# Attention operand layout: score contraction padded to a 64-row half, value product widened to 32 output rows per head, and the row-sum, inverse and output DMAs moved to match

A Trainium2 kernel in raw Bass, reviewed for correctness before it was run.

## The reference

~~~python
import numpy as np
import jax
import jax.numpy as jnp
def _softmax(x, axis=-1):
    return jax.nn.softmax(x, axis=axis)
def _gelu(x):
    return jax.nn.gelu(x, approximate=True)
def _silu(x):
    return jax.nn.silu(x)
def _sigmoid(x):
    return jax.nn.sigmoid(x)
def _layernorm(x, axis=-1, eps=1e-05):
    m = jnp.mean(x, axis=axis, keepdims=True)
    v = jnp.var(x, axis=axis, keepdims=True)
    return (x - m) / jnp.sqrt(v + eps)
def _scatter_add(tgt, idx, src, axis=0):
    return tgt.at[idx].add(src)
def _segment_sum(src, seg, n):
    return jax.ops.segment_sum(src, seg, n)
kernel_name = 'mk_seq_postln_d1_jaxref_r4_96a1fb'
def setup_inputs(seed: int=0):
    np.random.seed(seed)
    _w = jnp.asarray
    def _L0_attn_setup():
        import jax, jax.numpy as jnp
        import numpy as np
        B, T, D, H = (4, 512, 256, 16)
        HD = D // H
        NEG = -np.finfo(np.float32).max
        key = jax.random.key(seed)
        ks = jax.random.split(key, 9)
        s = 1.0 / np.sqrt(D)
        return {'x': jax.random.normal(ks[0], (B, T, D), jnp.float32), 'wq': jax.random.normal(ks[1], (D, D), jnp.float32) * s, 'bq': jax.random.normal(ks[2], (D,), jnp.float32) * 0.02, 'wk': jax.random.normal(ks[3], (D, D), jnp.float32) * s, 'bk': jax.random.normal(ks[4], (D,), jnp.float32) * 0.02, 'wv': jax.random.normal(ks[5], (D, D), jnp.float32) * s, 'bv': jax.random.normal(ks[6], (D,), jnp.float32) * 0.02, 'wo': jax.random.normal(ks[7], (D, D), jnp.float32) * s, 'bo': jax.random.normal(ks[8], (D,), jnp.float32) * 0.02}
    _L0_attn_in = _L0_attn_setup()
    def _L0_ffn_setup():
        import jax, jax.numpy as jnp
        import numpy as np
        D_MODEL = 256
        D_FF = 1024
        NUM_EXPERTS = 8
        B, N = (16, 256)
        key = jax.random.key(seed)
        ks = jax.random.split(key, 7)
        s_in = 1.0 / np.sqrt(D_MODEL)
        s_ff = 1.0 / np.sqrt(D_FF)
        return {'x': jax.random.normal(ks[0], (B, N, D_MODEL), dtype=jnp.float32), 'Wr': jax.random.uniform(ks[1], (D_MODEL, NUM_EXPERTS), jnp.float32, -s_in, s_in), 'br': jax.random.uniform(ks[2], (NUM_EXPERTS,), jnp.float32, -s_in, s_in), 'W1': jax.random.uniform(ks[3], (NUM_EXPERTS, D_MODEL, D_FF), jnp.float32, -s_in, s_in), 'b1': jax.random.uniform(ks[4], (NUM_EXPERTS, D_FF), jnp.float32, -s_in, s_in), 'W2': jax.random.uniform(ks[5], (NUM_EXPERTS, D_FF, D_MODEL), jnp.float32, -s_ff, s_ff), 'b2': jax.random.uniform(ks[6], (NUM_EXPERTS, D_MODEL), jnp.float32, -s_ff, s_ff)}
    _L0_ffn_in = _L0_ffn_setup()
    _d = {'L0_attn_x': _L0_attn_in['x'], 'L0_attn_wq': _L0_attn_in['wq'], 'L0_attn_bq': _L0_attn_in['bq'], 'L0_attn_wk': _L0_attn_in['wk'], 'L0_attn_bk': _L0_attn_in['bk'], 'L0_attn_wv': _L0_attn_in['wv'], 'L0_attn_bv': _L0_attn_in['bv'], 'L0_attn_wo': _L0_attn_in['wo'], 'L0_attn_bo': _L0_attn_in['bo'], 'L0_ffn_Wr': _L0_ffn_in['Wr'], 'L0_ffn_br': _L0_ffn_in['br'], 'L0_ffn_W1': _L0_ffn_in['W1'], 'L0_ffn_b1': _L0_ffn_in['b1'], 'L0_ffn_W2': _L0_ffn_in['W2'], 'L0_ffn_b2': _L0_ffn_in['b2']}
    _x0 = _d['L0_attn_x']
    _d['L0_attn_x'] = jax.random.normal(jax.random.fold_in(jax.random.key(seed), 1), (4, 1024, 256), dtype=_x0.dtype)
    del _x0
    return _d
def reference(L0_attn_x, L0_attn_wq, L0_attn_bq, L0_attn_wk, L0_attn_bk, L0_attn_wv, L0_attn_bv, L0_attn_wo, L0_attn_bo, L0_ffn_Wr, L0_ffn_br, L0_ffn_W1, L0_ffn_b1, L0_ffn_W2, L0_ffn_b2):
    def _L0_attn_ref(x, wq, bq, wk, bk, wv, bv, wo, bo):
        import jax, jax.numpy as jnp
        import numpy as np
        B, T, D, H = (4, 512, 256, 16)
        HD = D // H
        NEG = -np.finfo(np.float32).max
        b, t, d = x.shape
        def proj(w, bias):
            y = x @ w + bias
            return y.reshape(b, t, H, HD).transpose(0, 2, 1, 3)
        q = proj(wq, bq)
        k = proj(wk, bk)
        v = proj(wv, bv)
        scale = 1.0 / np.sqrt(HD).astype(np.float32)
        scores = jnp.einsum('bhqd,bhkd->bhqk', q, k) * scale
        mask = jnp.triu(jnp.full((t, t), NEG, jnp.float32), k=1)
        attn = jax.nn.softmax(scores + mask, axis=-1)
        out = jnp.einsum('bhqk,bhkd->bhqd', attn, v)
        out = out.transpose(0, 2, 1, 3).reshape(b, t, d)
        return out @ wo + bo
    def _L0_ffn_ref(x, Wr, br, W1, b1, W2, b2):
        import jax, jax.numpy as jnp
        import numpy as np
        D_MODEL = 256
        D_FF = 1024
        NUM_EXPERTS = 8
        B, N = (16, 256)
        scores = jnp.einsum('bh,he->be', x.mean(axis=1), Wr) + br
        top1 = jnp.argmax(scores, axis=-1)
        w1 = W1[top1]
        c1 = b1[top1]
        w2 = W2[top1]
        c2 = b2[top1]
        h = jax.nn.relu(jnp.einsum('bnh,bhf->bnf', x, w1) + c1[:, None, :])
        out = jnp.einsum('bnf,bfh->bnh', h, w2) + c2[:, None, :]
        return out
    x = L0_attn_x
    x = _layernorm(x + _L0_attn_ref(x, L0_attn_wq, L0_attn_bq, L0_attn_wk, L0_attn_bk, L0_attn_wv, L0_attn_bv, L0_attn_wo, L0_attn_bo), axis=-1)
    x = _layernorm(x + _L0_ffn_ref(x, L0_ffn_Wr, L0_ffn_br, L0_ffn_W1, L0_ffn_b1, L0_ffn_W2, L0_ffn_b2), axis=-1)
    return x
_drawn_inputs = setup_inputs
def setup_inputs(seed=0):
    import zlib
    import numpy as np
    out = dict(_drawn_inputs(seed))
    spreads = {}
    factors = {'L0_attn_bq': 8.0,
     'L0_attn_bk': 64.0,
     'L0_attn_bo': 2.962,
     'L0_ffn_b1': 4.001,
     'L0_ffn_b2': 3.171,
     'L0_attn_bv': 2.737}
    for name, (base, spread) in spreads.items():
        noise = np.random.default_rng([zlib.crc32(name.encode()), seed]).standard_normal(out[name].shape)
        drawn = base * np.exp(spread * noise) if base else spread * noise
        out[name] = jnp.asarray(drawn.astype(out[name].dtype))
    for name, factor in factors.items():
        out[name] = (out[name] * factor).astype(out[name].dtype)
    return out
~~~

## The kernel before

This version passed the check below.

Parts that the change does not touch are left out, as marked.

~~~python
from contextlib import ExitStack
import concourse.bass as bass
from concourse import mybir
F32 = mybir.dt.float32
F32R = mybir.dt.float32r
BF16 = mybir.dt.bfloat16
U32 = mybir.dt.uint32
ALU = mybir.AluOpType
ACT = mybir.ActivationFunctionType
AX_X = mybir.AxisListType.X
P = 128
HALF = P // 2
HD = 16
ROW = 32
G = 4
BANK = 512
PARTS = 2
EPS = 1e-5
MASKED = -3.0e38
DMA_DONE = 16
B, T, D, F, E = 4, 1024, 256, 1024, 8
C, M, FC = T // P, D // P, F // P
GROUPS = 4
PAIRS = 2
HALVES = 2
QUARTERS = 4
CHUNKS = 8
LAST = B * GROUPS
QT = BANK // 2
ROWS2 = 2 * HD
ROWS = 3 * HD
ROWS_EXP = ROWS + PARTS
EXP_UNITS = [
    [(0, 0, 4, 0)], [(1, 1, 3, 0), (3, 3, 1, 3)], [(2, 2, 2, 0), (6, 6, 2, 2)],
    [(0, 4, 4, 0)], [(1, 4, 4, 0)], [(2, 4, 4, 0)], [(3, 4, 4, 0)], [(4, 4, 4, 0)], [(5, 5, 3, 0), (7, 7, 1, 3)],
]
MAX_UNITS = [
    [(4, 0, 4, 0)], [(5, 0, 4, 0)], [(6, 0, 4, 0)], [(7, 0, 4, 0)],
    [(3, 0, 3, 0), (5, 4, 1, 3)], [(2, 0, 2, 0), (6, 4, 2, 2)], [(1, 0, 1, 0), (7, 4, 3, 1)],
    [(0, 0, 1, 0), (3, 3, 1, 1), (2, 2, 1, 2), (1, 1, 1, 3)], [(4, 4, 1, 0), (5, 5, 1, 1), (6, 6, 1, 2), (7, 7, 1, 3)],
]
UNITS = len(EXP_UNITS)
SLOTS = UNITS * G
DIAGONALS = [sum(j == q0 for j, q0, _, _ in unit) for unit in EXP_UNITS]
V_NEEDED = [max(j for j, *_ in unit) // 2 for unit in EXP_UNITS]
MAX_DIAGONALS = [7, 8]
MAX_DIAGONAL = [u in MAX_DIAGONALS for u in range(UNITS)]
CELLS = 8
CELL_ROWS = [0, 4, 3, 5, 2, 6, 1, 7]
FIRST_CELL = [8, 25, 42, 59, 21, 38, 55, 4, 15]
VALUES = [(0, [0], 0), (1, [0, 1], 0), (2, [0], 0), (3, [0], 1), (2, [1], 1), (4, [0], 1), (5, [0], 1), (6, [0], 1),
          (7, [0], 1), (8, [0, 1], 1)]
LAST_OF_HALF = [2, 9]
LAST_VALUE = [max(v for v, (u, _, _) in enumerate(VALUES) if u == tile) for tile in range(UNITS)]
MAX_ORDER = [0, 7, 1, 2, 8, 3, 4, 5, 6]
O_BANKS = 1
BANKS = 7
MAX_CAP = 3
EXP_CAP = 3
DENSE_CAP = 3
P_RING = 8
HIDDEN_RING = 2
LONE_MAX = 300
LONE_EXP = 300
NEVER = 10 ** 9
def max_tiles(half):
    return [(c, u) for c in range(half, G, 2) for u in MAX_ORDER]
class Plan:
    PE_TAIL, SIGNAL, SWITCH = 250, 80, 100
# ... lines 70 to 127 left out
PIECES = {"qk": (4, 432), "v": (4, 432), "bo": (2, 432), "rowturn": (1, 130), "wo": (4, 432), "sum": (1, 1800),
          "route": (1, 60), "turn": (1, 440), "ffn1": (2, 720), "ffn2": (8, 720)}
EMPTIES = {"qk": "parts", "v": "v_store", "bo": "add_bv", "rowturn": "negate", "wo": "ln_sum", "sum": "mean",
# ... lines 131 to 286 left out
class Array:
    SWITCH, SLACK = 100, 120
# ... lines 289 to 398 left out
def post_ln_layer(nc, x, xT, wq, wk, wv, bqkT, bvT, wo, bo, wr, br, w1, b1T, w2, b2, out):
# ... lines 400 to 402 left out
    with ExitStack() as ctx:
        def sb(name, shape, dt=F32):
            return ctx.enter_context(nc.sbuf_tensor(name, shape, dt))
        def ps(name, cols=BANK):
            return ctx.enter_context(nc.psum_tensor(name, [P, cols], F32))
        def sem(name):
            return ctx.enter_context(nc.semaphore(name))
# ... lines 410 to 426 left out
        row_max = sb("row_max", [P, G, C])
        neg_max = sb("neg_max", [G * C, PARTS, P], F32R)
        prob = [sb(f"prob{i}", [P, BANK]) for i in range(P_RING)]
        o_sb = [sb(f"o_sb{i}", [P, T]) for i in range(2)]
        sums = sb("sums", [P, G * T // P])
        inv_wide = sb("inv_wide", [P, T])
        attn = sb("attn", [P, PAIRS, T])
        x1 = [sb(f"x1_{i}", [P, C, D]) for i in range(2)]
        x1T_hi, x1T_lo = (sb(n, [P, M, QT], F32R) for n in ("x1T_hi", "x1T_lo"))
# ... lines 436 to 447 left out
        bank = [ps(f"bank{i}") for i in range(BANKS)]
        o_ps = [ps(f"o_ps{i}") for i in range(O_BANKS)]
        s_const_raw, s_const, s_rows_open = sem("s_const_raw"), sem("s_const"), sem("s_rows_open")
        s_qk_load, s_load, s_xT, s_bias = sem("s_qk_load"), sem("s_load"), sem("s_xT"), sem("s_bias")
        s_x = [sem(f"s_x{i}") for i in range(2)]
        s_w_load = [sem(f"s_w_load{i}") for i in range(4)]
        s_fill = [[sem(f"s_fill{i}_{c}") for c in range(G)] for i in range(3)]
        s_maxrow = [sem(f"s_maxrow{i}") for i in range(3)]
        s_sums, s_inv, s_spread = (sem(n) for n in ("s_sums", "s_inv", "s_spread"))
        s_attn = [sem(f"s_attn{i}") for i in range(2)]
        s_out = [sem(f"s_out{i}") for i in range(2)]
        s_max_scored, s_exp_scored, s_pv, s_dense = (sem(n) for n in ("s_max_scored", "s_exp_scored", "s_pv", "s_dense"))
# ... lines 460 to 468 left out
        CONSTANTS = 4
        HEADS_DONE = G * DMA_DONE
        QK_LOADS = 3 * DMA_DONE
        LOADS = 6 * DMA_DONE
        FILL = 4 * DMA_DONE
        MAXROW = 2 * PARTS * DMA_DONE
# ... lines 475 to 497 left out
                return s_score, plan.nth("pick", *unit)
            if kind == "turn":
                return s_x1T_lo, plan.nth("x1T_lo", *unit)
            return s_relu, plan.nth("relu", *unit)
        block = ctx.enter_context(nc.Block())
        @block.tensor
        def _(pe):
            TE = nc.tensor
            def claim(key):
                if plan.before[key] is not None:
                    taken, value = emptied(plan.before[key])
                    pe.wait_ge(taken, value)
                return bank[plan.bank[key]]
            def score(maximum, exp):
                m_pieces, e_pieces = [], []
                if maximum is not None:
                    g, c, u = maximum
                    slot, low = g % 3, HALF * (c % 2)
                    mq, mk = (a[slot][low:low + ROWS, c // 2, :] for a in (stack_q, stack_k))
                    m_pieces = MAX_UNITS[u]
                    pe.wait_ge(s_fill[slot][c], FILL * (g // 3 + 1))
                    m_to = claim(("max", *maximum))
                if exp is not None:
                    h, n = exp
                    slot, low, c = h % 3, HALF * (n % G % 2), n % G
                    eq, ek = (a[slot][low:low + ROWS_EXP, c // 2, :] for a in (stack_q, stack_k))
                    e_pieces = EXP_UNITS[n // G]
                    if n == 0:
                        pe.wait_ge(s_maxrow[slot], MAXROW * (h // 3 + 1))
                    e_to = claim(("exp", *exp))
                for s in range(max(len(m_pieces), len(e_pieces))):
                    for i, k0, count, at in m_pieces[s:s + 1]:
                        mm = TE.matmul(m_to[:, at * P:(at + count) * P], mq[:, i * P:(i + 1) * P],
                                       mk[:, k0 * P:(k0 + count) * P], start=True, stop=True)
                        if s == len(m_pieces) - 1:
                            mm.then_inc(s_max_scored, 1)
                    for j, q0, count, at in e_pieces[s:s + 1]:
                        mm = TE.matmul(e_to[:, at * P:(at + count) * P], ek[:, j * P:(j + 1) * P],
                                       eq[:, q0 * P:(q0 + count) * P], start=True, stop=True)
                        if s == len(e_pieces) - 1:
                            mm.then_inc(s_exp_scored, 1)
            def values(g, v):
                b, r, e = g // GROUPS, (g % GROUPS) // 2, g % 2
                u, pieces, half = VALUES[v]
                tile, to = g * SLOTS + u * G, o_ps[(2 * g + half) % O_BANKS]
                for i in range(V_NEEDED[u] + 1):
                    pe.wait_ge(s_v, plan.nth("v_store", b, i))
                older = 2 * g + half - O_BANKS
                if v in (0, 3) and older >= 0:
                    pe.wait_ge(s_o, plan.nth("o_store", older // 2, older % 2))
                for s, piece in enumerate(pieces):
                    j, q0, count, at = EXP_UNITS[u][piece]
                    col = (q0 - half * C // 2) * P
                    for c in range(G):
                        if s == 0 and DIAGONALS[u]:
                            pe.wait_ge(s_cut, plan.nth("cut", g, u * G + c))
                        elif s == 0:
                            pe.wait_ge(s_exp, plan.nth("prob", g, u * G + c))
                        mm = TE.matmul(to[ROW * c:ROW * c + HD + 1, col:col + count * P],
                                       v_ones[:, j, r * G + c, e * HD:(e + 1) * HD + 1],
                                       prob[(tile + c) % P_RING][:, at * P:(at + count) * P],
                                       start=(v in (0, 3)), stop=(v in (2, 9) and s == len(pieces) - 1))
                mm.then_inc(s_pv, 1)
            def dense_piece(n, piece):
                key = array.units[n]
                kind, *unit = key
                to = claim(key) if piece == 0 else bank[plan.bank[key]]
                if kind == "qk":
                    p, which, half = unit
                    if piece == 0:
                        pe.wait_ge(s_qk_load, QK_LOADS)
                        pe.wait_ge(s_xT, DMA_DONE * (p // PAIRS + 1))
                    i, j, m = piece // M, piece % M, p % PAIRS
                    tok = slice(half * BANK + i * QT, half * BANK + (i + 1) * QT)
                    mm = TE.matmul(to[:, i * QT:(i + 1) * QT], (wq_sb, wk_sb)[which][:, j, m * P:(m + 1) * P],
                                   xT_sb[:, j, tok], start=(j == 0), stop=(j == M - 1))
                    if piece == 3:
                        mm.then_inc(s_dense, 1)
                elif kind == "v":
                    b, t2 = unit
                    if piece == 0:
                        pe.wait_ge(s_load, LOADS)
                        pe.wait_ge(s_xT, DMA_DONE * (b + 1))
                    i, j = piece // M, piece % M
                    tok = (2 * t2 + i) * P
                    mm = TE.matmul(to[:, i * D:(i + 1) * D], xT_sb[:, j, tok:tok + P], wv_sb[:, j, :],
                                   start=(j == 0), stop=(j == M - 1))
                    if piece == 3:
                        mm.then_inc(s_dense, 1)
                elif kind == "bo":
                    pe.wait_ge(s_load, LOADS)
                    mm = TE.matmul(to[:, 0:D], bv_sb[:, piece:piece + 1].broadcast_to([P, P]), wo_sb[:, piece, :],
                                   start=(piece == 0), stop=(piece == PAIRS - 1))
                    if piece == PAIRS - 1:
                        mm.then_inc(s_dense, 1)
                elif kind == "rowturn":
                    g, = unit
                    pe.wait_ge(s_const, 1)
                    pe.wait_ge(s_rows, plan.nth("rows", g))
                    TE.transpose(to[0:G * C, 0:P], row_max[:, :, :].rearrange("p c i -> p (c i)"),
                                 identity[:, :]).then_inc(s_dense, 1)
                elif kind == "wo":
                    b, t2 = unit
                    if piece == 0:
                        for e in range(2):
                            pe.wait_ge(s_attn[e], HEADS_DONE * PAIRS * (b + 1))
                    i, r = piece // PAIRS, piece % PAIRS
                    tok = (2 * t2 + i) * P
                    mm = TE.matmul(to[:, i * D:(i + 1) * D], attn[:, r, tok:tok + P], wo_sb[:, r, :],
                                   start=(r == 0), stop=(r == PAIRS - 1))
                    if piece == 3:
                        mm.then_inc(s_dense, 1)
                elif kind == "sum":
                    b, = unit
                    for m in range(M):
                        for c in range(C):
                            if m == 0 and c % 2 == 0:
                                pe.wait_ge(s_ln_norm, plan.nth("ln_norm", "wo", b, c // 2))
                            mm = TE.matmul(to[:, m:m + 1], x1[b % 2][:, c, m * P:(m + 1) * P], ones[:, :],
                                           start=(c == 0), stop=(c == C - 1))
                    mm.then_inc(s_dense, 1)
                elif kind == "route":
                    b, = unit
                    pe.wait_ge(s_mean, plan.nth("mean", b))
                    for m in range(M):
                        mm = TE.matmul(to[0:1, 0:E], x1_mean[:, m:m + 1], wr_sb[:, m, :], start=(m == 0),
                                       stop=(m == M - 1))
                    mm.then_inc(s_dense, 1)
                elif kind == "turn":
                    b, q = unit
                    pe.wait_ge(s_ln_norm, plan.nth("ln_norm", "wo", b, q))
                    for m in range(M):
                        for i in range(2):
                            mm = TE.transpose(to[:, m * QT + i * P:m * QT + (i + 1) * P],
                                              x1[b % 2][:, 2 * q + i, m * P:(m + 1) * P], identity[:, :])
                    mm.then_inc(s_dense, 1)
                elif kind == "ffn1":
                    b, q, f2 = unit
                    if piece == 0:
                        pe.wait_ge(s_w_lo, max(plan.nth("w_lo", b, j) for j in range(CHUNKS // 2)))
                        pe.wait_ge(s_x1T_lo, plan.nth("x1T_lo", b, q))
                    cols = slice((2 * f2 + piece) * P, (2 * f2 + piece + 1) * P)
                    for m in range(M):
                        for w, a in ((w1_hi, x1T_hi), (w1_hi, x1T_lo), (w1_lo, x1T_hi)):
                            mm = TE.matmul(to[:, piece * QT:(piece + 1) * QT], w[:, m, cols], a[:, m, :],
                                           start=(m == 0 and w is w1_hi and a is x1T_hi),
                                           stop=(m == M - 1 and w is w1_lo))
                    if piece == 1:
                        mm.then_inc(s_dense, 1)
                else:
                    b, q = unit
                    i = piece // 4
                    if piece == 0:
                        pe.wait_ge(s_w_lo, max(plan.nth("w_lo", b, j) for j in range(CHUNKS)))
                    if i == 0:
                        pe.wait_ge(s_hidden_lo, plan.nth("hidden_lo", b, q, piece))
                    tok = slice(i * P, (i + 1) * P)
                    for f in (2 * (piece % 4), 2 * (piece % 4) + 1):
                        for h, w in ((hidden_hi, w2_hi), (hidden_hi, w2_lo), (hidden_lo, w2_hi)):
                            mm = TE.matmul(to[:, i * D:(i + 1) * D], h[:, f, tok], w[:, f, :],
                                           start=(f == 0 and h is hidden_hi and w is w2_hi),
                                           stop=(f == FC - 1 and h is hidden_lo))
                    if piece == 7:
                        mm.then_inc(s_dense, 1)
            pe.wait_ge(s_const, 3)
            for i in range(O_BANKS):
                for at in range(G):
                    TE.matmul(o_ps[i][:, at * P:(at + 1) * P], inv_wide[:, 0:P], identity[:, :], start=True, stop=True)
            for kind, *unit in plan.of("PE"):
                if kind == "score":
                    score(*unit)
                elif kind == "pv":
                    values(*unit)
                else:
                    dense_piece(*unit)
        @block.vector
        def _(dve):
            VE = nc.vector
            def take(g, c, u):
                if plan.first("take", g) == (g, c, u):
                    if g == 0:
                        dve.wait_ge(s_const, 2)
                    if g >= 2:
                        dve.wait_ge(s_rows, plan.nth("rows", g - 2))
                cells = partial_max[:, g % 2, head_row(c), :]
                if MAX_DIAGONAL[u]:
# ... lines 684 to 687 left out
                else:
                    dve.wait_ge(s_max_scored, plan.nth("max", g, c, u))
                    VE.tensor_reduce(cells[:, FIRST_CELL[u]:FIRST_CELL[u] + 4],
                                     bank[plan.bank[("max", g, c, u)]][:, :].rearrange("p (b k) -> p b k", b=4), AX_X,
                                     ALU.max).then_inc(s_max_taken, 1)
            def rows(g):
                dve.wait_ge(s_max_taken, max(plan.nth("take", g, c, u) for c in range(G) for u in range(UNITS)))
                if g:
# ... lines 696 to 701 left out
            def negate(g):
                rows = bank[plan.bank[("rowturn", g)]][0:G * C, 0:P]
                dve.wait_ge(s_dense, dense_done("rowturn", g))
                if g:
                    dve.wait_ge(s_maxrow[(g - 1) % 3], MAXROW * ((g - 1) // 3 + 1))
                VE.tensor_scalar(neg_max[:, 0, :], rows, -1.0, None, ALU.mult).then_inc(s_neg_hi, 1)
                dve.wait_ge(s_neg_hi, plan.nth("negate", g))
                VE.scalar_tensor_tensor(out=neg_max[:, 1, :], in0=rows, scalar=-1.0, in1=neg_max[:, 0, :].bitcast(F32),
                                        op0=ALU.mult, op1=ALU.subtract).then_inc(s_neg, 1)
            def parts_lo(p, which, half):
                cols = slice(half * BANK, (half + 1) * BANK)
                dve.wait_ge(s_parts_hi, plan.nth("parts_hi", p, which, half))
                VE.scalar_tensor_tensor(out=parts[:, which, 1, cols], in0=bank[plan.bank[("qk", p, which, half)]][:, :],
# ... lines 715 to 720 left out
            def v_store(b, t2):
                dve.wait_ge(s_dense, dense_done("v", b, t2))
                dve.wait_ge(s_const, CONSTANTS)
                dst = v_ones[:, 2 * t2:2 * t2 + 2, :, :].rearrange("p i h n -> p (i h) n")
                src = bank[plan.bank[("v", b, t2)]][:, :].rearrange("p (h e d) -> p h e d", e=2, d=HD)
                VE.tensor_copy(dst[:, :, 0:HD], src[:, :, 0, :])
                VE.tensor_copy(dst[:, :, HD + 1:], src[:, :, 1, :]).then_inc(s_v, 1)
            def invert(g):
                dve.wait_ge(s_sums, DMA_DONE * (g + 1))
                VE.reciprocal(sums[:, :], sums[:, :]).then_inc(s_recip, 1)
            def ln_sum(kind, b, q):
                rows = x1[b % 2][:, 2 * q:2 * q + 2, :]
                dve.wait_ge(s_dense, dense_done(kind, b, q))
                if kind == "wo":
                    dve.wait_ge(s_x_bo, plan.nth("x_bo", b, q))
                else:
                    dve.wait_ge(s_b2, plan.nth("add_b2", b, q))
                VE.tensor_tensor(rows, bank[plan.bank[(kind, b, q)]][:, :].rearrange("p (i d) -> p i d", i=2), rows,
                                 ALU.add).then_inc(s_ln_sum, 1)
            def ln_stat(kind, b, q):
# ... lines 741 to 751 left out
            def ln_norm(kind, b, q):
                k = norm_place(kind, q)
                dve.wait_ge(s_ln_pow, plan.nth("ln_pow", kind, b, q))
                for i in range(2):
                    row = x1[b % 2][:, 2 * q + i, :]
                    op = VE.tensor_scalar(row, row, ln_mv[:, k, i, 0:1], ln_rstd[:, k, i:i + 1], ALU.subtract, ALU.mult)
                op.then_inc(s_ln_norm, 1)
# ... lines 759 to 817 left out
        def _(act):
            SE = nc.scalar
# ... lines 820 to 842 left out
            def o_store(g, half):
                act.wait_ge(s_pv, plan.nth("pv", g, LAST_OF_HALF[half]))
                if g >= 2:
                    act.wait_ge(s_attn[g % 2], HEADS_DONE * (g // 2))
                SE.copy(o_sb[g % 2][:, half * BANK:(half + 1) * BANK], o_ps[(2 * g + half) % O_BANKS][:, :]).then_inc(s_o, 1)
            def w_round(b, j):
                act.wait_ge(s_w_load[j // 2], DMA_DONE * (b + 1))
# ... lines 850 to 883 left out
        def _(pool):
            GE = nc.gpsimd
            def cut_future(g, n):
                tile = g * SLOTS + n
                pool.wait_ge(s_exp, plan.nth("prob", g, n))
                for j, q0, count, at in EXP_UNITS[n // G]:
                    if j == q0:
                        part = prob[tile % P_RING][:, at * P:(at + 1) * P]
                        op = GE.affine_select(out=part, in_=part, compare_op=ALU.is_ge, fill=0.0, base=0, pattern=[[1, P]],
                                              channel_multiplier=-1)
                op.then_inc(s_cut, 1)
            def mask_future(g, c, u):
                tile = diagonal[c % 2][:, :].rearrange("p (b k) -> p b k", b=4)
                pool.wait_ge(s_diagonal, plan.nth("diagonal", g, c, u))
                GE.affine_select(out=tile, in_=tile, compare_op=ALU.is_ge, fill=MASKED, base=0, pattern=[[0, 4], [-1, P]],
                                 channel_multiplier=1).then_inc(s_masked, 1)
            def scale_rows(g, half):
                cols = slice(half * BANK, (half + 1) * BANK)
                pool.wait_ge(s_spread, HEADS_DONE * (g + 1))
                GE.tensor_tensor(o_sb[g % 2][:, cols], o_sb[g % 2][:, cols], inv_wide[:, cols], ALU.mult).then_inc(s_scaled, 1)
            def x_bo(b, t2):
                rows = x1[b % 2][:, 2 * t2:2 * t2 + 2, :]
                pool.wait_ge(s_x[b % 2], DMA_DONE * (b // 2 + 1))
                pool.wait_ge(s_bo, 1)
                GE.tensor_tensor(rows, rows, bo_sb[:, :].rearrange("p (o d) -> p o d", o=1).broadcast_to([P, 2, D]),
                                 ALU.add).then_inc(s_x_bo, 1)
            def ln_power(kind, b, q):
                k = norm_place(kind, q)
                pool.wait_ge(s_ln_var, plan.nth("ln_var", kind, b, q))
                GE.tensor_scalar(ln_var[:, k, :], ln_mv[:, k, :, 1], EPS, None, ALU.add).then_inc(s_ln_eps, 1)
                pool.wait_ge(s_ln_eps, plan.nth("ln_pow", kind, b, q))
                GE.tensor_tensor(ln_rstd[:, k, :], ln_var[:, k, :], minus_half[:, :], ALU.pow).then_inc(s_ln_pow, 1)
            def w_rest(b, j):
                hi, lo = w_chunk(w1_hi, w2_hi, j), w_chunk(w1_lo, w2_lo, j)
                pool.wait_ge(s_w_hi, plan.nth("w_hi", b, j))
                GE.tensor_tensor(lo, w_raw(xT_sb, j), hi.bitcast(F32), ALU.subtract).then_inc(s_w_lo, 1)
            def add_b2(b, q):
                rows = x1[b % 2][:, 2 * q:2 * q + 2, :]
                pool.wait_ge(s_bias, 2 * DMA_DONE * (b + 1))
                pool.wait_ge(s_dense, max(dense_done("turn", b, q), dense_done("sum", b)))
                GE.tensor_tensor(rows, rows, b2_sb[:, :].rearrange("p (o d) -> p o d", o=1).broadcast_to([P, 2, D]),
                                 ALU.add).then_inc(s_b2, 1)
            def hidden_rest(b, q, f2):
                hi, lo = (h[:, 2 * f2:2 * f2 + 2, :].rearrange("p f t -> p (f t)") for h in (hidden_hi, hidden_lo))
                n = plan.nth("relu", b, q, f2)
                pool.wait_ge(s_hidden_hi, plan.nth("hidden_hi", b, q, f2))
                GE.tensor_tensor(lo, hidden[(n - 1) % HIDDEN_RING][:, :], hi.bitcast(F32),
                                 ALU.subtract).then_inc(s_hidden_lo, 1)
            GE.memset(identity[:, :], 0.0).then_inc(s_const_raw, 1)
            GE.memset(ones[:, :], 1.0)
            GE.memset(minus_half[:, :], -0.5)
            pool.wait_ge(s_const_raw, 1)
            GE.affine_select(out=identity[:, :], in_=identity[:, :], compare_op=ALU.not_equal, fill=1.0, base=0,
                             pattern=[[-1, P]], channel_multiplier=1).then_inc(s_const, 1)
            GE.memset(stack_k[0][:, :, :].bitcast(F32), 1.0).then_inc(s_rows_open, 1)
            GE.memset(partial_max[:, :, :, :], MASKED).then_inc(s_const, 1)
            GE.memset(inv_wide[:, :], 1.0).then_inc(s_const, 1)
            for i in range(1, 3):
                GE.memset(stack_k[i][:, :, :].bitcast(F32), 1.0).then_inc(s_rows_open, 1)
            GE.memset(v_ones[:, :, :, :], 1.0).then_inc(s_const, 1)
            for kind, *unit in plan.of("POOL"):
                if kind == "cut":
                    cut_future(*unit)
                elif kind == "mask":
                    mask_future(*unit)
                elif kind == "scale":
                    scale_rows(*unit)
                elif kind == "x_bo":
                    x_bo(*unit)
                elif kind == "ln_pow":
                    ln_power(*unit)
                elif kind == "w_lo":
                    w_rest(*unit)
                elif kind == "add_b2":
                    add_b2(*unit)
                else:
                    hidden_rest(*unit)
        @block.sync
        def _(sp):
            DMA = nc.sync
            experts = {}
            def load_for_qk():
                DMA.dma_start(xT_sb[:, :, :], xT[0].rearrange("(m p) t -> p m t", p=P)).then_inc(s_xT, DMA_DONE)
                for dst, src in ((wq_sb, wq), (wk_sb, wk)):
                    DMA.dma_start(dst[:, :, :], src.rearrange("(m p) n -> p m n", p=P)).then_inc(s_qk_load, DMA_DONE)
                DMA.dma_start(bqk_sb[:, :, :], bqkT).then_inc(s_qk_load, DMA_DONE)
            def load():
                for dst, src in ((wv_sb, wv), (wo_sb, wo), (wr_sb, wr)):
                    DMA.dma_start(dst[:, :, :], src.rearrange("(m p) n -> p m n", p=P)).then_inc(s_load, DMA_DONE)
                DMA.dma_start(bv_sb[:, :], bvT).then_inc(s_load, DMA_DONE)
                DMA.dma_start(bo_sb[:, :], bo.partition_broadcast(P)).then_inc(s_load, DMA_DONE)
                DMA.dma_start(br_sb[:, :], br).then_inc(s_load, DMA_DONE)
            def xT_done(b):
                sp.wait_ge(s_dense, max(dense_done("qk", 2 * b + 1, which, half) for which in range(2) for half in range(2)))
                sp.wait_ge(s_dense, max(dense_done("v", b, t2) for t2 in range(C // 2)))
            def xT_load(b):
                xT_done(b - 1)
                if b >= 2:
                    sp.wait_ge(s_w_lo, max(plan.nth("w_lo", b - 2, j) for j in range(CHUNKS)))
                DMA.dma_start(xT_sb[:, :, :], xT[b].rearrange("(m p) t -> p m t", p=P)).then_inc(s_xT, DMA_DONE)
            def x_load(b):
                if b >= 2:
                    sp.wait_ge(s_out[b % 2], DMA_DONE * QUARTERS * (b // 2))
                DMA.dma_start(x1[b % 2][:, :, :], x[b].rearrange("(c p) d -> p c d", p=P)).then_inc(s_x[b % 2], DMA_DONE)
            def fill(g, c):
                slot, p = g % 3, g // 2
                lane = (g % 2) * G + c
                src = parts[lane * HD:(lane + 1) * HD, :, :, :].bitcast(F32)
                sp.wait_ge(s_parts, max(plan.nth("parts", p, which, half) for which in range(2) for half in range(2)))
                if g < 3:
                    sp.wait_ge(s_rows_open, slot + 1)
                else:
                    sp.wait_ge(s_exp_scored, (g - 2) * SLOTS)
                low, at, done = HALF * (c % 2), c // 2, s_fill[slot][c]
                q, k = stack_q[slot][:, at, :].bitcast(F32), stack_k[slot][:, at, :].bitcast(F32)
                DMA.dma_start(q[low:low + ROWS2, :], src[:, 0, :, :]).then_inc(done, DMA_DONE)
                DMA.dma_start(k[low:low + ROWS2, :], src[:, 1, 0:1, :].broadcast_to([HD, 2, T])).then_inc(done, DMA_DONE)
                DMA.dma_start(q[low + ROWS2:low + ROWS, :], src[:, 0, 0, :]).then_inc(done, DMA_DONE)
                DMA.dma_start(k[low + ROWS2:low + ROWS, :], src[:, 1, 1, :]).then_inc(done, DMA_DONE)
            def send_max(g):
                sp.wait_ge(s_neg, plan.nth("negate", g))
                if g >= 3:
                    sp.wait_ge(s_exp_scored, (g - 2) * SLOTS)
                for i in range(PARTS):
                    for half in range(2):
                        row = HALF * half + ROWS + i
                        DMA.dma_start(stack_q[g % 3][row:row + 1, :, :].rearrange("p c t -> p (c t)").bitcast(F32),
                                      neg_max[half * G * C // 2:(half + 1) * G * C // 2, i, :].bitcast(F32)
                                      ).then_inc(s_maxrow[g % 3], DMA_DONE)
            def send_sums(g):
                sp.wait_ge(s_o, max(plan.nth("o_store", g, half) for half in range(HALVES)))
                if g:
                    sp.wait_ge(s_inv, DMA_DONE * g)
                DMA.dma_start(sums[:, :], o_sb[g % 2][HD * (1 - g % 2)::ROW, :]).then_inc(s_sums, DMA_DONE)
            def send_inv(g):
                sp.wait_ge(s_recip, plan.nth("invert", g))
                if g:
                    sp.wait_ge(s_scaled, max(plan.nth("scale", g - 1, half) for half in range(HALVES)))
                else:
                    sp.wait_ge(s_const, CONSTANTS)
                DMA.dma_start(inv_wide[g % 2::ROW, :], sums[:, :]).then_inc(s_inv, DMA_DONE)
            def spread_inv(g):
                sp.wait_ge(s_inv, DMA_DONE * (g + 1))
                for c in range(G):
                    row = ROW * c + g % 2
                    DMA.dma_start(inv_wide[row + 1:row + HD, :],
                                  inv_wide[row:row + 1, :].rearrange("p (o t) -> p o t", o=1).broadcast_to([1, HD - 1, T])
                                  ).then_inc(s_spread, DMA_DONE)
            def send_o(g):
                r = (g % GROUPS) // 2
                sp.wait_ge(s_scaled, max(plan.nth("scale", g, half) for half in range(HALVES)))
                if g >= GROUPS:
                    sp.wait_ge(s_dense, max(dense_done("wo", g // GROUPS - 1, t2) for t2 in range(C // 2)))
                for c in range(G):
                    row, to = ROW * c + g % 2, ROW * c + HD * (g % 2)
                    DMA.dma_start(attn[to:to + HD, r, :], o_sb[g % 2][row:row + HD, :]).then_inc(s_attn[g % 2], DMA_DONE)
            def load_expert(b):
                sp.wait_ge(s_pick, plan.nth("pick", b))
                experts[b] = nc.sync.value_load(expert_at[0:1, 0:1], min_val=0, max_val=E - 1)
            def load_biases(b):
                if b:
                    sp.wait_ge(s_relu, max(plan.nth("relu", b - 1, q, f2) for q in range(QUARTERS) for f2 in range(FC // 2)))
                    sp.wait_ge(s_b2, max(plan.nth("add_b2", b - 1, q) for q in range(QUARTERS)))
                DMA.dma_start(b1_sb[:, :], b1T[bass.ds(experts[b], 1), :, :].rearrange("e p f -> p (e f)")).then_inc(s_bias, DMA_DONE)
                DMA.dma_start(b2_sb[:, :], b2[bass.ds(experts[b], 1), :].broadcast_to([P, D])).then_inc(s_bias, DMA_DONE)
            def load_weights(b, i):
                if i < 2:
                    xT_done(min(b + 1, B - 1))
                else:
                    sp.wait_ge(s_w_lo, max(plan.nth("w_lo", b, j) for j in range(2 * i - 4, 2 * i - 2)))
                if i < M:
                    src = w1[bass.ds(experts[b], 1), i * P:(i + 1) * P, :].rearrange("e p f -> p (e f)")
                    DMA.dma_start(xT_sb[:, i % 2, :], src).then_inc(s_w_load[i], DMA_DONE)
                else:
                    f = (i - M) * FC // 2
                    src = w2[bass.ds(experts[b], 1), f * P:f * P + T // 2, :].rearrange("e (f p) d -> p (e f) d", p=P)
                    DMA.dma_start(xT_sb[:, i % 2, :].rearrange("p (f d) -> p f d", d=D), src).then_inc(s_w_load[i], DMA_DONE)
            def store(b, q):
                sp.wait_ge(s_ln_norm, plan.nth("ln_norm", "ffn2", b, q))
                DMA.dma_start(out[b].rearrange("(c p) d -> p c d", p=P)[:, 2 * q:2 * q + 2, :],
                              x1[b % 2][:, 2 * q:2 * q + 2, :]).then_inc(s_out[b % 2], DMA_DONE)
            for kind, *unit in plan.of("SP"):
# ... lines 1066 to 1111 left out
def kernel(L0_attn_x, L0_attn_wq, L0_attn_bq, L0_attn_wk, L0_attn_bk, L0_attn_wv, L0_attn_bv, L0_attn_wo,
# ... lines 1113 to 1117 left out
    D = x.shape[-1]
    E = L0_ffn_W1.shape[0]
    def by_place(a, axis):
        shape = a.shape[:axis] + (D // P, 2, G, HD) + a.shape[axis + 1:]
        return a.reshape(shape).swapaxes(axis + 1, axis + 2).reshape(a.shape)
    bqkT = np.stack([np.asarray(L0_attn_bq).reshape(-1, P).T, np.asarray(L0_attn_bk).reshape(-1, P).T], axis=1)
# ... lines 1124 to 1134 left out
    for name, a in layouts.items():
        a = np.ascontiguousarray(a)
        arrays[f"in_{name}"] = a
        args.append(nc.dram_tensor(f"in_{name}", a.shape, mybir.dt.from_np(a.dtype), kind="ExternalInput").ap())
    out = nc.dram_tensor("out", x.shape, mybir.dt.from_np(x.dtype), kind="ExternalOutput").ap()
# ... lines 1140 to 1143 left out
~~~

## The change

Each head's score operands now fill their 64-partition half: 48 data rows, 14 rows of zero queries against unit keys, and the two negated-maximum rows at 62 and 63. The maximum pass contracts the first 62 rows and the exponential pass all 64. The value product takes a 32-column window of `v_ones` shifted by the head parity, so every quadrant of `o_ps` is fully written and the start-up matmuls that initialised that bank can go. Even heads then sit in rows 0–15 of each quadrant and odd heads in rows 16–31, so scaling and copying to `attn` use the same rows on both sides.

~~~diff
--- before.py
+++ after.py
@@ -28,9 +28,10 @@
 LAST = B * GROUPS
 QT = BANK // 2
 ROWS2 = 2 * HD
 ROWS = 3 * HD
-ROWS_EXP = ROWS + PARTS
+ROWS_EXP = HALF
+ROWS_MAX = HALF - PARTS
 EXP_UNITS = [
     [(0, 0, 4, 0)], [(1, 1, 3, 0), (3, 3, 1, 3)], [(2, 2, 2, 0), (6, 6, 2, 2)],
     [(0, 4, 4, 0)], [(1, 4, 4, 0)], [(2, 4, 4, 0)], [(3, 4, 4, 0)], [(4, 4, 4, 0)], [(5, 5, 3, 0), (7, 7, 1, 3)],
 ]
@@ -512,9 +513,9 @@
                 m_pieces, e_pieces = [], []
                 if maximum is not None:
                     g, c, u = maximum
                     slot, low = g % 3, HALF * (c % 2)
-                    mq, mk = (a[slot][low:low + ROWS, c // 2, :] for a in (stack_q, stack_k))
+                    mq, mk = (a[slot][low:low + ROWS_MAX, c // 2, :] for a in (stack_q, stack_k))
                     m_pieces = MAX_UNITS[u]
                     pe.wait_ge(s_fill[slot][c], FILL * (g // 3 + 1))
                     m_to = claim(("max", *maximum))
                 if exp is not None:
@@ -552,10 +553,10 @@
                         if s == 0 and DIAGONALS[u]:
                             pe.wait_ge(s_cut, plan.nth("cut", g, u * G + c))
                         elif s == 0:
                             pe.wait_ge(s_exp, plan.nth("prob", g, u * G + c))
-                        mm = TE.matmul(to[ROW * c:ROW * c + HD + 1, col:col + count * P],
-                                       v_ones[:, j, r * G + c, e * HD:(e + 1) * HD + 1],
+                        mm = TE.matmul(to[ROW * c:ROW * (c + 1), col:col + count * P],
+                                       v_ones[:, j, r * G + c, e:e + ROW],
                                        prob[(tile + c) % P_RING][:, at * P:(at + count) * P],
                                        start=(v in (0, 3)), stop=(v in (2, 9) and s == len(pieces) - 1))
                 mm.then_inc(s_pv, 1)
             def dense_piece(n, piece):
@@ -658,12 +659,8 @@
                                            start=(f == 0 and h is hidden_hi and w is w2_hi),
                                            stop=(f == FC - 1 and h is hidden_lo))
                     if piece == 7:
                         mm.then_inc(s_dense, 1)
-            pe.wait_ge(s_const, 3)
-            for i in range(O_BANKS):
-                for at in range(G):
-                    TE.matmul(o_ps[i][:, at * P:(at + 1) * P], inv_wide[:, 0:P], identity[:, :], start=True, stop=True)
             for kind, *unit in plan.of("PE"):
                 if kind == "score":
                     score(*unit)
                 elif kind == "pv":
@@ -934,13 +931,15 @@
             GE.memset(minus_half[:, :], -0.5)
             pool.wait_ge(s_const_raw, 1)
             GE.affine_select(out=identity[:, :], in_=identity[:, :], compare_op=ALU.not_equal, fill=1.0, base=0,
                              pattern=[[-1, P]], channel_multiplier=1).then_inc(s_const, 1)
-            GE.memset(stack_k[0][:, :, :].bitcast(F32), 1.0).then_inc(s_rows_open, 1)
+            GE.memset(stack_k[0][:, :, :].bitcast(F32), 1.0)
+            GE.memset(stack_q[0][:, :, :].bitcast(F32), 0.0).then_inc(s_rows_open, 1)
             GE.memset(partial_max[:, :, :, :], MASKED).then_inc(s_const, 1)
             GE.memset(inv_wide[:, :], 1.0).then_inc(s_const, 1)
             for i in range(1, 3):
-                GE.memset(stack_k[i][:, :, :].bitcast(F32), 1.0).then_inc(s_rows_open, 1)
+                GE.memset(stack_k[i][:, :, :].bitcast(F32), 1.0)
+                GE.memset(stack_q[i][:, :, :].bitcast(F32), 0.0).then_inc(s_rows_open, 1)
             GE.memset(v_ones[:, :, :, :], 1.0).then_inc(s_const, 1)
             for kind, *unit in plan.of("POOL"):
                 if kind == "cut":
                     cut_future(*unit)
@@ -1005,28 +1004,28 @@
                 if g >= 3:
                     sp.wait_ge(s_exp_scored, (g - 2) * SLOTS)
                 for i in range(PARTS):
                     for half in range(2):
-                        row = HALF * half + ROWS + i
+                        row = HALF * half + ROWS_MAX + i
                         DMA.dma_start(stack_q[g % 3][row:row + 1, :, :].rearrange("p c t -> p (c t)").bitcast(F32),
                                       neg_max[half * G * C // 2:(half + 1) * G * C // 2, i, :].bitcast(F32)
                                       ).then_inc(s_maxrow[g % 3], DMA_DONE)
             def send_sums(g):
                 sp.wait_ge(s_o, max(plan.nth("o_store", g, half) for half in range(HALVES)))
                 if g:
                     sp.wait_ge(s_inv, DMA_DONE * g)
-                DMA.dma_start(sums[:, :], o_sb[g % 2][HD * (1 - g % 2)::ROW, :]).then_inc(s_sums, DMA_DONE)
+                DMA.dma_start(sums[:, :], o_sb[g % 2][HD - g % 2::ROW, :]).then_inc(s_sums, DMA_DONE)
             def send_inv(g):
                 sp.wait_ge(s_recip, plan.nth("invert", g))
                 if g:
                     sp.wait_ge(s_scaled, max(plan.nth("scale", g - 1, half) for half in range(HALVES)))
                 else:
                     sp.wait_ge(s_const, CONSTANTS)
-                DMA.dma_start(inv_wide[g % 2::ROW, :], sums[:, :]).then_inc(s_inv, DMA_DONE)
+                DMA.dma_start(inv_wide[HD * (g % 2)::ROW, :], sums[:, :]).then_inc(s_inv, DMA_DONE)
             def spread_inv(g):
                 sp.wait_ge(s_inv, DMA_DONE * (g + 1))
                 for c in range(G):
-                    row = ROW * c + g % 2
+                    row = ROW * c + HD * (g % 2)
                     DMA.dma_start(inv_wide[row + 1:row + HD, :],
                                   inv_wide[row:row + 1, :].rearrange("p (o t) -> p o t", o=1).broadcast_to([1, HD - 1, T])
                                   ).then_inc(s_spread, DMA_DONE)
             def send_o(g):
@@ -1034,10 +1033,10 @@
                 sp.wait_ge(s_scaled, max(plan.nth("scale", g, half) for half in range(HALVES)))
                 if g >= GROUPS:
                     sp.wait_ge(s_dense, max(dense_done("wo", g // GROUPS - 1, t2) for t2 in range(C // 2)))
                 for c in range(G):
-                    row, to = ROW * c + g % 2, ROW * c + HD * (g % 2)
-                    DMA.dma_start(attn[to:to + HD, r, :], o_sb[g % 2][row:row + HD, :]).then_inc(s_attn[g % 2], DMA_DONE)
+                    rows = slice(ROW * c + HD * (g % 2), ROW * c + HD * (g % 2) + HD)
+                    DMA.dma_start(attn[rows, r, :], o_sb[g % 2][rows, :]).then_inc(s_attn[g % 2], DMA_DONE)
             def load_expert(b):
                 sp.wait_ge(s_pick, plan.nth("pick", b))
                 experts[b] = nc.sync.value_load(expert_at[0:1, 0:1], min_val=0, max_val=E - 1)
             def load_biases(b):
~~~

## The check

The check is the build for the chip, then a run in the instruction-level simulator with its race detector on. The run must end, and the outputs must be finite and agree with the reference within bounds. The ways it can end:

A. it passes
B. a data race: two accesses to the same memory (SBUF, PSUM or DRAM) that nothing orders, a PSUM bank conflict among them
C. a semaphore race: a wait that different increments can meet, or an increment or clear that is not ordered with a wait and can change what the wait sees
D. deadlock or hang: instructions wait on each other for ever, whether the build finds the cycle, the simulator stops, or the run times out
E. NaN or inf turns up in an output or on the way
F. wrong values: finite, but they differ from the reference by more than the check allows
G. a read of memory that was never written or still holds another tile's data, or an access out of bounds
H. the build refuses the kernel: no space, an operand or instruction that the hardware rules do not allow, or a check of the builder such as low-precision accumulation
I. the chip stops the program with an error

## The review, before the run

**Rows 48–63 of the score stacks (most at risk).** `fill` writes rows 0–31 and 32–47 only, so the maximum pass now reads 14 rows that no DMA fills.
- They come from `GE.memset(stack_q[0][:, :, :].bitcast(F32), 0.0).then_inc(s_rows_open, 1)` and its twin in the loop. `stack_k` holds 1.0 there, so each product is 0.
- Nothing rewrites rows 48–61, so they stay valid when a slot is reused for g ≥ 3.
- `send_max` writes rows 62, 63, 126 and 127. The maximum pass stops at `ROWS_MAX` = 62, so it never sees unset or stale maxima.

**Order of the new memsets.**
- `s_rows_open` still counts 1, 2, 3, and `fill` waits for `slot + 1` when g < 3.
- The `stack_k` memset lost its own increment, but the later `stack_q` memset on the same engine carries one. The passing version already relied on this: `cut_future` increments only on its last `affine_select`, and the `ones` memset has no increment.
- `send_max(g)` overwrites memset bytes without waiting on `s_rows_open`. It waits on `s_neg`, which follows rowturn, takes, maximum matmuls, `s_fill`, then `fill`'s wait. The chain is closed.
- For g ≥ 3, both writers wait for `s_exp_scored` at `(g - 2) * SLOTS`, so group g−3 has finished reading.

**Value window.** `v_store` writes columns 0–15 and `HD + 1:`, so the last dimension is 33 with the one at column 16.
- e=0 takes 0:32: v0 in rows 0–15, sum in row 16, part of v1 in rows 17–31.
- e=1 takes 1:33: part of v0 in rows 0–14, sum in row 15, v1 in rows 16–31.
- The slice ends at 33, inside the tensor. All columns are set by the memset or by both copies before `s_v`.
- Overwriting `v_ones` for the next batch already had to follow the odd head's reads of the same blocks, so the wider window adds no new hazard.

**Sums, inverse, spread, output.**
- `HD - g % 2` gives row 16 for even g and 15 for odd, as computed above. Each `::ROW` slice has 4 rows.
- `inv_wide` is written at row 0 or 16 and spread over the next 15 rows; the largest is 112 + 15 = 127.
- `send_o` copies rows 0–15 or 16–31 to the same `attn` rows as before.
- `send_inv(g)` still waits for `scale` of g−1, and `spread_inv` for `s_inv`. `scale_rows` waits for `HEADS_DONE * (g + 1)` = 64(g+1), met by four DMAs of 16 per group.
- Rows of the other parity are scaled by 1.0 or the previous inverse. They stay finite and are never copied to `attn`.

**Removed PSUM initialisation.** `o_store` copies all 128 partitions of `o_ps`.
- Four heads times 32 rows now cover 128. Values 0 and 3 each start with a 4-block piece at column 0, so all 512 columns are written with `start=True`.
- Each head owns one quadrant. The Trainium skill's page "PSUM — Partial Sum Buffer" says a starting matmul clears written bits per bank and quadrant, so the four starts do not disturb one another.
- Bank reuse is still held by the `s_o` wait with `older`.

**Removed `s_const` ≥ 3 wait on PE.**
- `identity` is covered by rowturn's `pe.wait_ge(s_const, 1)`.
- `ones` was memset before that increment, and "sum" follows rowturn on PE.
- `v_ones` goes through `s_v`, which follows `s_const` at 4.
- `partial_max` and `inv_wide` have waits on DVE and SP.
- PE no longer reads `inv_wide`.

**Operand legality.** Contractions of 62 and 64 rows start at partition 0 or 64, and outputs start at 0, 32, 64 or 96. These are positions the skill's TensorE page allows, and they are unchanged. `v_ones` is set without a bitcast, so it is plain fp32; the odd start of 1 is element-aligned, and the 33-wide rows already gave odd starts.

**Least trust.** The declarations of `stack_q` and `stack_k` are not shown; row 127 needs 128 partitions. The `HALF` offsets and the whole-tensor memsets make that the natural size.

Chances: A 92%, B 2%, C 1%, D 1%, E 1%, F 1%, G 1%, H 1%, I 0%.

Forecast: A.

## The result

The version passed the check. It also gave the right result on a Trainium2 chip.

## Which parts matter

Each of these was run through the same check:

- the change without its part at lines 662 to 938 (from `pe.wait_ge(s_const, 3)`) of the kernel before: read memory that it had not written, or went out of bounds ("RuntimeError: Attempt to read data for sbuf tensor stack_q0 (id: 22) accessed memory that's partially uninitialized")
- the change without its part at lines 942 to 1009 (from `GE.memset(stack_k[i][:, :, :].bitcast(F32), 1.0).then_inc(s_rows_open,`) of the kernel before: read memory that it had not written, or went out of bounds ("RuntimeError: Attempt to read data for sbuf tensor stack_q1 (id: 23) accessed memory that's partially uninitialized")
- the change without its part at lines 1017 to 1024 (from `DMA.dma_start(sums[:, :], o_sb[g % 2][HD * (1 - g % 2)::ROW, :]).then_`) of the kernel before: gave wrong values ("output 0 (4, 1024, 256): relative error 1.087e+00 (under 2e-2 is asked for); farthest at (0, 932, 242): 2.4766173362731934 for -3.8882992267608643")

## Why

**The score padding is the riskiest place.** `fill` writes rows 0–31 (`q[low:low + ROWS2, :]`) and rows 32–47 (`q[low + ROWS2:low + ROWS, :]`) of each half. The maximum pass now contracts `low:low + ROWS_MAX`, 62 rows, so rows 48–61 of both stacks must come from somewhere else.

They come from the Pool memsets: 0.0 in `stack_q`, 1.0 in `stack_k`. The 14 extra products are 0 and the score is unchanged. No later line printed writes those rows, so they survive the reuse of a slot for g ≥ 3.

Two runs bear on this.
- Without the part holding the `stack_q[0]` memset, the simulator stopped on `stack_q0` as partially uninitialized.
- Without the part holding the loop's memsets, it stopped on `stack_q1`. That part also moves the row in `send_max`, so the run does not test the row move by itself. The message names the missing fill.

**The order of the memsets.** `s_rows_open` still rises once per slot, and `fill` waits for `slot + 1`. The increment now sits on the `stack_q` memset, second of two on one engine. The Trainium skill's GPSIMD Engine Reference says an instruction completes only when all eight cores are done, and that each core starts the next instruction after its share of the last. The second completion therefore covers the first. Had the increment stayed on the `stack_k` memset alone, `fill` could have started while the zeros were still being written (not run).

**The maximum rows.** `row = HALF * half + ROWS_MAX + i` gives 62, 63, 126 and 127. `ROWS_EXP` = 64 reaches them and `ROWS_MAX` = 62 stops short. A maximum pass of 64 rows would, from g = 3 on, have added the old maxima of group g−3 (not run).

**The value rows.** `v_ones[:, j, r * G + c, e:e + ROW]` puts v0 in rows 0–15 and the sum in row 16 for e = 0. For e = 1 it puts the sum in row 15 and v1 in rows 16–31. Every DMA after it has to agree.

The third run put back the old sums source and inverse destination while the new spread and output rows stayed.
- For even g nothing differs: `HD * (1 - g % 2)` and `HD - g % 2` both give 16, and both inverse rows are 0.
- For odd g the old lines read row 0, which is a value column, and write row 1, while `spread_inv` copies from row 16.
- By the printed lines row 16 still holds the 1.0 of the start-up memset, so the odd heads would go out undivided.
- The result was a relative error of 1.087. The run gives that figure; the odd-head account is read from the code.

**The dropped PSUM fill.** `o_store` copies all 128 partitions of `o_ps`. Each head now writes `to[ROW * c:ROW * (c + 1), ...]`, 32 rows by four heads. Values 0 and 3 start with a four-block piece at column 0, so all 512 columns are written. With the old 17-row output and no start-up matmuls, rows 17–31 of each quadrant would never have been written (not run).

**Not settled.** No run isolates the widened matmul, the 62-row limit, the `send_max` row, or the new rows in `spread_inv` and `send_o`. The declarations of the stacks and the order made by `plan` are not in the printed lines. For those the passing run is evidence.

## On a chip

The simulator starts unwritten memory as NaN and has its own timing, while on a chip PSUM keeps what the last kernel left, as the Trainium skill's page "PSUM — Partial Sum Buffer" states, so a missed fill could show differently there. The code closes this by writing all 128 rows of `o_ps` with `start=True`, and the version gave the right result on a Trainium2 chip, which speaks for the timing of that run only.

## The review in hindsight

The forecast was right. Two steps decided it. The first asked who writes rows 48–61 ("`fill` writes rows 0–31 and 32–47 only") and traced them to the new memsets; the two uninitialized-read runs fail in that place. The second worked out the sum row ("row 16 for even g and 15 for odd") and the inverse row ("written at row 0 or 16") per parity, the two lines that the wrong-values run put back.

One step was thinner than the rest: "Overwriting `v_ones` for the next batch already had to follow the odd head's reads of the same blocks". It quotes no wait, and the printed `v_store` has none on `s_pv`. It also leaves out that the odd head now reads columns 1–15. The claim that the wider window adds no new hazard still holds: each head already read part of the same block, and `v_store` makes both copies after the same waits, so an order that covered the old columns covers the new ones.

## What to carry to other kernels

When a contraction is widened, name for every slot the instruction that writes each added row of both operands, and check that one side is zero and the other finite; a missing fill in a single slot already stopped the check here. When a layout shifts by parity, compute the row of every producer and consumer for both parities: here the old and new formulas agree for even heads, so a test of even heads alone would see nothing. Before a start-up fill of PSUM is dropped, check that the real writes cover every row and column that is later copied out, that the first of them overwrites instead of accumulating, and that nothing else relied on the wait that went with the fill.
